# Recommender embedding head: multi-hot means, rate lookup, linear layer

A Trainium2 kernel in raw Bass, and a series of changes to it. Each change is traced through the code, then its result is given.

The batch is handled in four quarters of 512 columns, and the 0/1 inputs of each quarter, apart from the last 10 director rows, stream in as 10 slabs of 8 chunks through a five-slot raw ring and a two-slot bf16 ring, converted half by the vector engine and half by the scalar engine. Each multi-hot weight is split once into three bf16 parts, and a slot of ones beside them lets the same matmuls also produce the row sums, so that each multi-hot group fills two PSUM banks: high and middle parts in one, sums and low part in the other. The scalar engine copies the finished banks into `him` and `slo`, the vector engine takes reciprocals of the sums, and the tensor engine applies the linear layer to the copies. The vector engine scales each multi-hot group's linear result by its reciprocal and adds it into `out_sb`, which the sync engine stores. All engines run unsynchronized except for counting semaphores, whose thresholds in the quarter loops are mostly multiples of the quarter index plus an offset.

## The reference

~~~python
import numpy as np
import jax
import jax.numpy as jnp
def _softmax(x, axis=-1):
    return jax.nn.softmax(x, axis=axis)
def _gelu(x):
    return jax.nn.gelu(x, approximate=True)
def _silu(x):
    return jax.nn.silu(x)
def _sigmoid(x):
    return jax.nn.sigmoid(x)
def _layernorm(x, axis=-1, eps=1e-05):
    m = jnp.mean(x, axis=axis, keepdims=True)
    v = jnp.var(x, axis=axis, keepdims=True)
    return (x - m) / jnp.sqrt(v + eps)
def _scatter_add(tgt, idx, src, axis=0):
    return tgt.at[idx].add(src)
def _segment_sum(src, seg, n):
    return jax.ops.segment_sum(src, seg, n)
kernel_name = 'mk_rec_standalone_d1_rec_r8_39cea7'
def setup_inputs(seed: int=0):
    np.random.seed(seed)
    _w = jnp.asarray
    def _rec_inputs():
        import jax
        import jax.numpy as jnp
        _rk = jax.random.key(seed)
        r_rate_idx = jax.random.randint(jax.random.fold_in(_rk, 1), (2048,), 0, 6, jnp.int32)
        r_genre_idx = jax.random.randint(jax.random.fold_in(_rk, 2), (2048, 25), 0, 2, jnp.int32)
        r_director_idx = jax.random.randint(jax.random.fold_in(_rk, 3), (2048, 2186), 0, 2, jnp.int32)
        r_actors_idx = jax.random.randint(jax.random.fold_in(_rk, 4), (2048, 8030), 0, 2, jnp.int32)
        return (r_rate_idx, r_genre_idx, r_director_idx, r_actors_idx)
    r_rate_idx, r_genre_idx, r_director_idx, r_actors_idx = _rec_inputs()
    def _L0_rec_setup():
        import jax, jax.numpy as jnp
        import numpy as np
        NUM_RATE, NUM_GENRE, NUM_DIRECTOR, NUM_ACTOR = (6, 25, 2186, 8030)
        EMB_DIM = 64
        B = 2048
        def _multihot_emb(idx_int, W):
            x = idx_int.astype(jnp.float32)
            emb = jnp.einsum('bv,ev->be', x, W)
            return emb / jnp.sum(x, axis=1, keepdims=True)
        key = jax.random.key(seed)
        ks = jax.random.split(key, 10)
        rate_idx = jax.random.randint(ks[0], (B,), 0, NUM_RATE)
        genre_idx = jax.random.randint(ks[1], (B, NUM_GENRE), 0, 2)
        director_idx = jax.random.randint(ks[2], (B, NUM_DIRECTOR), 0, 2)
        actors_idx = jax.random.randint(ks[3], (B, NUM_ACTOR), 0, 2)
        emb_rate = jax.random.normal(ks[4], (NUM_RATE, EMB_DIM), jnp.float32)
        W_genre = jax.random.normal(ks[5], (EMB_DIM, NUM_GENRE), jnp.float32) / np.sqrt(NUM_GENRE)
        W_director = jax.random.normal(ks[6], (EMB_DIM, NUM_DIRECTOR), jnp.float32) / np.sqrt(NUM_DIRECTOR)
        W_actor = jax.random.normal(ks[7], (EMB_DIM, NUM_ACTOR), jnp.float32) / np.sqrt(NUM_ACTOR)
        W_lin = jax.random.normal(ks[8], (EMB_DIM, 4 * EMB_DIM), jnp.float32) / np.sqrt(4 * EMB_DIM)
        b_lin = jax.random.normal(ks[9], (EMB_DIM,), jnp.float32) * 0.01
        return {'rate_idx': rate_idx, 'genre_idx': genre_idx, 'director_idx': director_idx, 'actors_idx': actors_idx, 'emb_rate': emb_rate, 'W_genre': W_genre, 'W_director': W_director, 'W_actor': W_actor, 'W_lin': W_lin, 'b_lin': b_lin}
    _L0_rec_all = _L0_rec_setup()
    _L0_rec_in = {k: v for k, v in _L0_rec_all.items() if k in ('emb_rate', 'W_genre', 'W_director', 'W_actor', 'W_lin', 'b_lin')}
    del _L0_rec_all
    return {'r_rate_idx': r_rate_idx, 'r_genre_idx': r_genre_idx, 'r_director_idx': r_director_idx, 'r_actors_idx': r_actors_idx, 'L0_rec_emb_rate': _L0_rec_in['emb_rate'], 'L0_rec_W_genre': _L0_rec_in['W_genre'], 'L0_rec_W_director': _L0_rec_in['W_director'], 'L0_rec_W_actor': _L0_rec_in['W_actor'], 'L0_rec_W_lin': _L0_rec_in['W_lin'], 'L0_rec_b_lin': _L0_rec_in['b_lin']}
def reference(r_rate_idx, r_genre_idx, r_director_idx, r_actors_idx, L0_rec_emb_rate, L0_rec_W_genre, L0_rec_W_director, L0_rec_W_actor, L0_rec_W_lin, L0_rec_b_lin):
    import jax
    import jax.numpy as jnp
    def _L0_rec_ref(rate_idx, genre_idx, director_idx, actors_idx, emb_rate, W_genre, W_director, W_actor, W_lin, b_lin):
        import jax, jax.numpy as jnp
        import numpy as np
        NUM_RATE, NUM_GENRE, NUM_DIRECTOR, NUM_ACTOR = (6, 25, 2186, 8030)
        EMB_DIM = 64
        B = 2048
        def _multihot_emb(idx_int, W):
            x = idx_int.astype(jnp.float32)
            emb = jnp.einsum('bv,ev->be', x, W)
            return emb / jnp.sum(x, axis=1, keepdims=True)
        rate_emb = emb_rate[rate_idx]
        genre_emb = _multihot_emb(genre_idx, W_genre)
        director_emb = _multihot_emb(director_idx, W_director)
        actors_emb = _multihot_emb(actors_idx, W_actor)
        feats = jnp.concatenate((rate_emb, genre_emb, director_emb, actors_emb), axis=1)
        return jnp.einsum('bf,ef->be', feats, W_lin) + b_lin
    y = _L0_rec_ref(r_rate_idx, r_genre_idx, r_director_idx, r_actors_idx, L0_rec_emb_rate, L0_rec_W_genre, L0_rec_W_director, L0_rec_W_actor, L0_rec_W_lin, L0_rec_b_lin)
    return y
_drawn_inputs = setup_inputs
def setup_inputs(seed=0):
    import zlib
    import numpy as np
    out = dict(_drawn_inputs(seed))
    spreads = {}
    factors = {'L0_rec_W_director': 64.0, 'L0_rec_W_actor': 200.0}
    for name, (base, spread) in spreads.items():
        noise = np.random.default_rng([zlib.crc32(name.encode()), seed]).standard_normal(out[name].shape)
        drawn = base * np.exp(spread * noise) if base else spread * noise
        out[name] = jnp.asarray(drawn.astype(out[name].dtype))
    for name, factor in factors.items():
        out[name] = (out[name] * factor).astype(out[name].dtype)
    return out
~~~

## The kernel

This version passes the check below.

~~~python
from contextlib import ExitStack
import concourse.bass as bass
from concourse import mybir
ALU = mybir.AluOpType
ACT = mybir.ActivationFunctionType
AX_X = mybir.AxisListType.X
BF16 = mybir.dt.bfloat16
F32 = mybir.dt.float32
I32 = mybir.dt.int32
U32 = mybir.dt.uint32
P = 128
E = 64
RATES, GENRES, DIRECTORS, ACTORS = 6, 25, 2186, 8030
BATCH = 2048
NQ = 4
COLS = BATCH // NQ
DIR_CHUNKS = DIRECTORS // P
DIR_TAIL = DIRECTORS - DIR_CHUNKS * P
ACT_CHUNKS = ACTORS // P
ACT_TAIL = ACTORS - ACT_CHUNKS * P
GENRE_AT = 96
CHUNKS = DIR_CHUNKS + 1 + ACT_CHUNKS
SLAB = 8
HALF = SLAB // 2
SLABS = CHUNKS // SLAB
SHARED = DIR_CHUNKS
assert CHUNKS % SLAB == 0 and ACT_TAIL <= GENRE_AT and GENRE_AT + GENRES <= P and DIR_CHUNKS == 2 * SLAB + 1
W_GENRE, W_DIRTAIL, W_STREAM = 0, 1, 2
WSLOTS = W_STREAM + CHUNKS
W_FIRST = W_STREAM + DIR_CHUNKS
PIECE = 16
W_PIECES = [(0, 10), (10, W_FIRST)] + [(at, min(at + PIECE, WSLOTS)) for at in range(W_FIRST, WSLOTS, PIECE)]
XRING = 5
BRING = 2
assert SLABS % XRING == 0 and SLABS % BRING == 0
WORDS = HALF * COLS // 2
FORBIDDEN = 0xFFFFFFFF ^ 0x3F803F80
GEN, DIR, ACTR = 0, 1, 2
def rec_head(nc, x_stream, x_dirtail, rate, w_all, emb_rate_t, w_lin_t, bias, out_t):
    with ExitStack() as ctx:
        def sb(name, shape, dt):
            return ctx.enter_context(nc.sbuf_tensor(name, shape, dt))
        def bank(name):
            return ctx.enter_context(nc.psum_tensor(name, [P, COLS], F32))
        def sem(name):
            return ctx.enter_context(nc.semaphore(name))
        x_raw = sb("x_raw", [P, XRING, 2, HALF * COLS], I32)
        x_bf = sb("x_bf", [P, BRING, 2, HALF * COLS], BF16)
        w32 = sb("w32", [P, WSLOTS, E], F32)
        w_parts = sb("w_parts", [P, WSLOTS, 4, E], BF16)
        tail_raw = sb("tail_raw", [DIR_TAIL, COLS], I32)
        tail_bf = sb("tail_bf", [DIR_TAIL, COLS], BF16)
        rate_i = sb("rate_i", [RATES, COLS], I32)
        onehot = sb("onehot", [RATES, COLS], F32)
        rate_wrap = sb("rate_wrap", [RATES, COLS], F32)
        row_no_i = sb("row_no_i", [RATES, 1], I32)
        row_no = sb("row_no", [RATES, 1], F32)
        emb_t = sb("emb_t", [E, RATES], F32)
        lin_rate = sb("lin_rate", [E, E], F32)
        lin_twice = sb("lin_twice", [P, 3, E], F32)
        lin_low = sb("lin_low", [P, 3, E], F32)
        rate_table = sb("rate_table", [RATES, E], F32)
        bias_sb = sb("bias_sb", [E, 1], F32)
        products = sb("products", [P, 2, 2, COLS], F32)
        him = products[:, 0]
        slo = products[:, 1]
        w_rest = products[:, :, :, :].rearrange("p a b n -> p a (b n)").rearrange("p a (s e) -> p a s e", e=E)
        inv = sb("inv", [E, 2, COLS], F32)
        term = sb("term", [E, COLS], F32)
        out_sb = sb("out_sb", [E, COLS], F32)
        seen = sb("seen", [P, 2, WORDS], U32)
        worst = sb("worst", [P, 1], F32)
        ones_f = sb("ones_f", [P, 1], F32)
        wide = sb("wide", [1, 1], I32)
        dir_hm, dir_sl = bank("dir_hm"), bank("dir_sl")
        gen_hm, gen_sl = bank("gen_hm"), bank("gen_sl")
        act_hm, act_sl = bank("act_hm"), bank("act_sl")
        lin0, lin1 = bank("lin0"), bank("lin1")
        landed = [[sem(f"x_landed_{r}_{h}") for h in range(2)] for r in range(XRING)]
        w_landed = [sem(f"w_landed_{i}") for i in range(2)]
        tail_landed, rate_landed, small_landed = sem("tail_landed"), sem("rate_landed"), sem("small_landed")
        conv = [sem("conv_by_vector"), sem("conv_by_scalar")]
        checked = sem("checked")
        used = sem("slabs_used")
        hi_done, rest_done, mid_done, lo_done = sem("hi_done"), sem("rest_done"), sem("mid_done"), sem("lo_done")
        tail_conv, tail_seen = sem("tail_conv"), sem("tail_seen")
        zeroed = sem("zeroed")
        pool_step = sem("pool_step")
        rate_step = sem("rate_step")
        onehot_ready = sem("onehot_ready")
        table_mm, table_ready = sem("table_mm"), sem("table_ready")
        dir_mm, gen_mm = sem("dir_mm"), sem("gen_mm")
        copied = sem("products_copied")
        sums_copied = sem("sums_copied")
        inverted = sem("sums_inverted")
        lin_mm = sem("linear_mm")
        merged = sem("merged")
        term_ready = sem("term_ready")
        out_done = sem("out_done")
        or_step, verdict_mm, verdict = sem("or_step"), sem("verdict_mm"), sem("verdict")
        block = ctx.enter_context(nc.Block())
        first_cols = W_FIRST * E
        @block.sync
        def _(sp):
            sp.dma_start(w32[:, 0:W_FIRST, :].rearrange("p s e -> p (s e)"), w_all[:, 0:first_cols]).then_inc(w_landed[0], 16)
            sp.dma_start(tail_raw[:, :], x_dirtail[:, 0:COLS]).then_inc(tail_landed, 16)
            sp.dma_start(rate_i[:, :], rate[:, 0:COLS].broadcast_to([RATES, COLS])).then_inc(rate_landed, 16)
            sp.dma_start(w32[:, W_FIRST:, :].rearrange("p s e -> p (s e)"), w_all[:, first_cols:]).then_inc(w_landed[1], 16)
            for r in range(XRING):
                for h in range(2):
                    sp.dma_start(x_raw[:, r, h, :], x_stream[r, h]).then_inc(landed[r][h], 16)
            def refill(q, s):
                for h in range(2):
                    sp.wait_ge(conv[h], q * SLABS + s + 1)
                    sp.dma_start(x_raw[:, s % XRING, h, :],
                                 x_stream[bass.ds(q * SLABS + s + XRING, 1), h].rearrange("s p n -> (s p) n")
                                 ).then_inc(landed[s % XRING][h], 16)
            def store(q):
                sp.wait_ge(merged, 4 * q + 4)
                sp.dma_start(out_t[:, bass.ds(q * COLS, COLS)], out_sb[:, :]).then_inc(out_done, 16)
            with sp.Fori(0, NQ - 1) as q:
                for s in range(SLABS):
                    refill(q, s)
                store(q)
                sp.wait_ge(tail_conv, q + 1)
                sp.dma_start(tail_raw[:, :], x_dirtail[:, bass.ds((q + 1) * COLS, COLS)]).then_inc(tail_landed, 16)
                sp.wait_ge(onehot_ready, q + 1)
                sp.dma_start(rate_i[:, :], rate[:, bass.ds((q + 1) * COLS, COLS)].broadcast_to([RATES, COLS])
                             ).then_inc(rate_landed, 16)
            for s in range(SLABS - XRING):
                refill(NQ - 1, s)
            store(NQ - 1)
            sp.wait_ge(out_done, 16 * NQ)
        @block.gpsimd
        def _(pool):
            nc.gpsimd.memset(w_parts[:, :, 2, :], 1.0).then_inc(pool_step, 1)
            pool.wait_ge(pool_step, 1)
            nc.gpsimd.memset(w_parts[GENRE_AT:P, W_STREAM + SHARED, 2, :], 0.0).then_inc(pool_step, 1)
            pool.wait_ge(pool_step, 2)
            for start in range(0, GENRE_AT, 32):
                nc.gpsimd.memset(w_parts[start:start + 32, W_GENRE, 2, :], 0.0).then_inc(pool_step, 1)
                pool.wait_ge(pool_step, 3 + start // 32)
            nc.gpsimd.memset(ones_f[:, :], 1.0).then_inc(pool_step, 1)
            pool.wait_ge(pool_step, 6)
            nc.gpsimd.memset(lin_low[0:E, :, :], 0.0).then_inc(pool_step, 1)
            pool.wait_ge(pool_step, 7)
            nc.gpsimd.iota(row_no_i[:, :], [[0, 1]], base=0, channel_multiplier=1).then_inc(pool_step, 1)
            pool.wait_ge(pool_step, 8)
            nc.gpsimd.tensor_copy(row_no[:, :], row_no_i[:, :]).then_inc(pool_step, 1)
            pool.wait_ge(pool_step, 9)
            for q in range(NQ):
                pool.wait_ge(rate_landed, 16 * q + 16)
                if q >= 1:
                    pool.wait_ge(lin_mm, 4 * q)
                nc.gpsimd.tensor_copy(onehot[:, :], rate_i[:, :]).then_inc(rate_step, 1)
                pool.wait_ge(rate_step, 4 * q + 1)
                nc.gpsimd.tensor_scalar(rate_wrap[:, :], onehot[:, :], 0.0, float(RATES), ALU.is_lt, ALU.mult).then_inc(rate_step, 1)
                pool.wait_ge(rate_step, 4 * q + 2)
                nc.gpsimd.tensor_tensor(onehot[:, :], onehot[:, :], rate_wrap[:, :], ALU.add).then_inc(rate_step, 1)
                pool.wait_ge(rate_step, 4 * q + 3)
                nc.gpsimd.tensor_scalar(rate_wrap[:, :], onehot[:, :], 0.0, float(RATES - 1), ALU.max, ALU.min).then_inc(rate_step, 1)
                pool.wait_ge(rate_step, 4 * q + 4)
                nc.gpsimd.tensor_scalar(onehot[:, :], rate_wrap[:, :], row_no[:, 0:1], None, ALU.is_equal).then_inc(onehot_ready, 1)
        def group_copy(bank_hm, bank_sl, slot):
            nc.scalar.copy(slo[:, slot, :], bank_sl[:, :]).then_inc(sums_copied, 1)
            nc.scalar.copy(him[:, slot, :], bank_hm[:, :]).then_inc(copied, 1)
        @block.scalar
        def _(act):
            small = [(emb_t[:, :], emb_rate_t), (lin_rate[:, :], w_lin_t[0:E, :]), (bias_sb[:, :], bias)]
            for g in range(3):
                rows = w_lin_t[(g + 1) * E:(g + 2) * E, :]
                small += [(lin_twice[0:E, g, :], rows), (lin_twice[E:P, g, :], rows), (lin_low[E:P, g, :], rows)]
            for dst, src in small:
                act.dma_start(dst, src).then_inc(small_landed, 16)
            def piece_mid(i):
                lo, hi = W_PIECES[i]
                act.wait_ge(rest_done, i + 1)
                nc.scalar.copy(w_parts[:, lo:hi, 1, :], w_rest[:, i % 2, 0:hi - lo, :]).then_inc(mid_done, 1)
            for i, (lo, hi) in enumerate(W_PIECES):
                act.wait_ge(w_landed[int(lo >= W_FIRST)], 16)
                nc.scalar.copy(w_parts[:, lo:hi, 0, :], w32[:, lo:hi, :]).then_inc(hi_done, 1)
                if i >= 1:
                    piece_mid(i - 1)
            piece_mid(len(W_PIECES) - 1)
            with act.Fori(0, NQ) as q:
                act.wait_ge(tail_landed, 16 * q + 16)
                act.wait_ge(dir_mm, q)
                act.wait_ge(tail_seen, q)
                nc.scalar.copy(tail_bf[:, :], tail_raw[:, :]).then_inc(tail_conv, 1)
                for s in range(SLABS):
                    act.wait_ge(landed[s % XRING][1], (q * (SLABS // XRING) + s // XRING + 1) * 16)
                    if s >= BRING:
                        act.wait_ge(used, q * SLABS + s - BRING + 1)
                        act.wait_ge(checked, q * SLABS + s - BRING + 1)
                    else:
                        act.wait_ge(used, q * SLABS)
                        act.wait_ge(checked, q * SLABS)
                    nc.scalar.copy(x_bf[:, s % BRING, 1, :], x_raw[:, s % XRING, 1, :]).then_inc(conv[1], 1)
                    if s == 4:
                        act.wait_ge(dir_mm, q + 1)
                        act.wait_ge(lin_mm, 4 * q)
                        act.wait_ge(inverted, 3 * q)
                        group_copy(dir_hm, dir_sl, 0)
                        act.wait_ge(gen_mm, q + 1)
                        group_copy(gen_hm, gen_sl, 1)
                act.wait_ge(used, (q + 1) * SLABS)
                act.wait_ge(lin_mm, 4 * q + 2)
                act.wait_ge(inverted, 3 * q + 1)
                group_copy(act_hm, act_sl, 0)
        @block.vector
        def _(dve):
            nc.vector.memset(seen[:, :, :], 0).then_inc(zeroed, 1)
            def piece_lo(i):
                lo, hi = W_PIECES[i]
                dve.wait_ge(mid_done, i + 1)
                nc.vector.tensor_tensor(w_parts[:, lo:hi, 3, :], w_rest[:, i % 2, 0:hi - lo, :], w_parts[:, lo:hi, 1, :],
                                        ALU.subtract).then_inc(lo_done, 1)
            for i, (lo, hi) in enumerate(W_PIECES):
                dve.wait_ge(hi_done, i + 1)
                if i >= 2:
                    dve.wait_ge(lo_done, i - 1)
                nc.vector.tensor_tensor(w_rest[:, i % 2, 0:hi - lo, :], w32[:, lo:hi, :], w_parts[:, lo:hi, 0, :],
                                        ALU.subtract).then_inc(rest_done, 1)
                if i >= 1:
                    piece_lo(i - 1)
            piece_lo(len(W_PIECES) - 1)
            dve.wait_ge(zeroed, 1)
            dve.wait_ge(table_mm, 1)
            nc.vector.tensor_copy(rate_table[:, :], lin0[0:RATES, 0:E]).then_inc(table_ready, 1)
            def add_term(q, order, bank_lin, slot, group):
                dve.wait_ge(lin_mm, 4 * q + order + 1)
                dve.wait_ge(inverted, 3 * q + group)
                nc.vector.tensor_tensor(term[:, :], bank_lin[0:E, :], inv[:, slot, :], ALU.mult).then_inc(term_ready, 1)
                dve.wait_ge(term_ready, 3 * q + group)
                dve.wait_ge(merged, 4 * q + order)
                nc.vector.tensor_tensor(out_sb[:, :], out_sb[:, :], term[:, :], ALU.add).then_inc(merged, 1)
            with dve.Fori(0, NQ) as q:
                dve.wait_ge(tail_conv, q + 1)
                dve.wait_ge(checked, q * SLABS)
                tail_seen_words = seen[0:DIR_TAIL, 0, 0:COLS // 2]
                nc.vector.tensor_tensor(tail_seen_words, tail_seen_words, tail_bf[:, :].bitcast(U32),
                                        ALU.bitwise_or).then_inc(tail_seen, 1)
                dve.wait_ge(tail_seen, q + 1)
                for s in range(SLABS):
                    dve.wait_ge(landed[s % XRING][0], (q * (SLABS // XRING) + s // XRING + 1) * 16)
                    if s >= BRING:
                        dve.wait_ge(used, q * SLABS + s - BRING + 1)
                    else:
                        dve.wait_ge(used, q * SLABS)
                    dve.wait_ge(checked, q * SLABS + s)
                    nc.vector.tensor_copy(x_bf[:, s % BRING, 0, :], x_raw[:, s % XRING, 0, :]).then_inc(conv[0], 1)
                    dve.wait_ge(conv[0], q * SLABS + s + 1)
                    nc.vector.tensor_tensor(seen[:, 0, :], seen[:, 0, :], x_bf[:, s % BRING, 0, :].bitcast(U32), ALU.bitwise_or)
                    dve.wait_ge(conv[1], q * SLABS + s + 1)
                    nc.vector.tensor_tensor(seen[:, 1, :], seen[:, 1, :], x_bf[:, s % BRING, 1, :].bitcast(U32),
                                            ALU.bitwise_or).then_inc(checked, 1)
                    if s == 5:
                        dve.wait_ge(sums_copied, 3 * q + 1)
                        dve.wait_ge(merged, 4 * q)
                        nc.vector.reciprocal(inv[:, 0, :], slo[0:E, 0, :]).then_inc(inverted, 1)
                        dve.wait_ge(sums_copied, 3 * q + 2)
                        nc.vector.reciprocal(inv[:, 1, :], slo[0:E, 1, :]).then_inc(inverted, 1)
                    if s == 6:
                        dve.wait_ge(lin_mm, 4 * q + 1)
                        dve.wait_ge(small_landed, 16 * 12)
                        dve.wait_ge(out_done, 16 * q)
                        nc.vector.tensor_scalar(out_sb[:, :], lin1[0:E, :], bias_sb[:, 0:1], None, ALU.add).then_inc(merged, 1)
                        add_term(q, 1, lin0, 0, 1)
                    if s == 7:
                        add_term(q, 2, lin1, 1, 2)
                dve.wait_ge(sums_copied, 3 * q + 3)
                nc.vector.reciprocal(inv[:, 0, :], slo[0:E, 0, :]).then_inc(inverted, 1)
                add_term(q, 3, lin0, 0, 3)
            dve.wait_ge(checked, NQ * SLABS)
            nc.vector.tensor_tensor(seen[:, 0, :], seen[:, 0, :], seen[:, 1, :], ALU.bitwise_or).then_inc(or_step, 1)
            dve.wait_ge(or_step, 1)
            nc.vector.tensor_scalar(seen[:, 1, :], seen[:, 0, :], FORBIDDEN, None, ALU.bitwise_and).then_inc(or_step, 1)
            dve.wait_ge(or_step, 2)
            nc.vector.tensor_reduce(worst[:, :], seen[:, 1, :], AX_X, ALU.max).then_inc(or_step, 1)
            dve.wait_ge(verdict_mm, 1)
            nc.vector.tensor_scalar(wide[:, :], lin1[0:1, 0:1], 0.0, None, ALU.is_gt).then_inc(verdict, 1)
        @block.tensor
        def _(pe):
            def group_mm(slot, rhs, bank_hm, bank_sl, start, rows=P):
                nc.tensor.matmul(bank_hm[:, :], w_parts[0:rows, slot, 0:2, :].rearrange("p a e -> p (a e)"), rhs,
                                 start=start, stop=False, skip_group_check=True)
                return nc.tensor.matmul(bank_sl[:, :], w_parts[0:rows, slot, 2:4, :].rearrange("p a e -> p (a e)"), rhs,
                                        start=start, stop=False, skip_group_check=True)
            def chunk(s, j):
                return x_bf[:, bass.ds(s % BRING, 1), j // HALF, (j % HALF) * COLS:(j % HALF + 1) * COLS].rearrange("p s n -> p (s n)")
            def slot_mm(s, j, banks, start=False):
                hm, sl = banks
                w_hm = w_parts[:, bass.ds(s * SLAB + j + W_STREAM, 1), 0:2, :].rearrange("p s a e -> p (s a e)")
                w_sl = w_parts[:, bass.ds(s * SLAB + j + W_STREAM, 1), 2:4, :].rearrange("p s a e -> p (s a e)")
                nc.tensor.matmul(hm[:, :], w_hm, chunk(s, j), start=start, stop=False, skip_group_check=True)
                return nc.tensor.matmul(sl[:, :], w_sl, chunk(s, j), start=start, stop=False, skip_group_check=True)
            def slab_mm(q, s, banks, first=False):
                for j in range(SLAB):
                    if j % HALF == 0:
                        pe.wait_ge(conv[j // HALF], q * SLABS + s + 1)
                    last = slot_mm(s, j, banks, first and j == 0)
                last.then_inc(used, 1)
                return last
            def linear(g, bank_lin, slot):
                nc.tensor.matmul(bank_lin[0:E, :], lin_twice[:, g, :], him[:, slot, :], start=True, stop=False)
                return nc.tensor.matmul(bank_lin[0:E, :], lin_low[:, g, :], slo[:, slot, :], start=False, stop=True)
            pe.wait_ge(small_landed, 16 * 12)
            nc.tensor.matmul(lin0[0:RATES, 0:E], emb_t[:, :], lin_rate[:, :], start=True, stop=True).then_inc(table_mm, 1)
            pe.wait_ge(pool_step, 7)
            pe.wait_ge(lo_done, len(W_PIECES))
            pe.wait_ge(mid_done, len(W_PIECES))
            pe.wait_ge(hi_done, len(W_PIECES))
            pe.wait_ge(table_ready, 1)
            director, actor, genre = (dir_hm, dir_sl), (act_hm, act_sl), (gen_hm, gen_sl)
            with pe.Fori(0, NQ) as q:
                pe.wait_ge(tail_conv, q + 1)
                group_mm(W_DIRTAIL, tail_bf[:, :], *director, True, DIR_TAIL)
                with pe.Fori(0, 2) as s:
                    slab_mm(q, s, director)
                pe.wait_ge(conv[0], q * SLABS + 3)
                slot_mm(2, 0, director).then_inc(dir_mm, 1)
                group_mm(W_GENRE, chunk(2, 1), *genre, True).then_inc(gen_mm, 1)
                pe.wait_ge(copied, 3 * q)
                slot_mm(2, 1, actor, True)
                for j in range(2, SLAB):
                    if j == HALF:
                        pe.wait_ge(conv[1], q * SLABS + 3)
                    last = slot_mm(2, j, actor)
                last.then_inc(used, 1)
                with pe.Fori(3, 6) as s:
                    slab_mm(q, s, actor)
                pe.wait_ge(merged, 4 * q)
                pe.wait_ge(onehot_ready, q + 1)
                nc.tensor.matmul(lin1[0:E, :], rate_table[:, :], onehot[:, :],
                                 start=True, stop=True).then_inc(lin_mm, 1)
                pe.wait_ge(copied, 3 * q + 1)
                linear(DIR, lin0, 0).then_inc(lin_mm, 1)
                slab_mm(q, 6, actor)
                pe.wait_ge(merged, 4 * q + 1)
                pe.wait_ge(copied, 3 * q + 2)
                linear(GEN, lin1, 1).then_inc(lin_mm, 1)
                with pe.Fori(7, SLABS) as s:
                    slab_mm(q, s, actor)
                pe.wait_ge(merged, 4 * q + 2)
                pe.wait_ge(copied, 3 * q + 3)
                linear(ACTR, lin0, 0).then_inc(lin_mm, 1)
            pe.wait_ge(or_step, 3)
            pe.wait_ge(merged, 4 * NQ)
            nc.tensor.matmul(lin1[0:1, 0:1], worst[:, :], ones_f[:, :], start=True, stop=True).then_inc(verdict_mm, 1)
def _layout(a, np):
    x = np.zeros((CHUNKS * P, BATCH), a["r_actors_idx"].dtype)
    full_d, full_a = DIR_CHUNKS * P, ACT_CHUNKS * P
    x[0:full_d] = a["r_director_idx"][:, 0:full_d].T
    x[full_d:full_d + ACT_TAIL] = a["r_actors_idx"][:, full_a:].T
    x[full_d + GENRE_AT:full_d + GENRE_AT + GENRES] = a["r_genre_idx"].T
    x[full_d + P:] = a["r_actors_idx"][:, 0:full_a].T
    x = x.reshape(SLABS, 2, HALF, P, NQ, COLS).transpose(4, 0, 1, 3, 2, 5)
    stream = np.ascontiguousarray(x).reshape(NQ * SLABS, 2, P, HALF * COLS)
    w = np.zeros((WSLOTS, P, E), a["L0_rec_W_actor"].dtype)
    w[W_GENRE, GENRE_AT:GENRE_AT + GENRES] = a["L0_rec_W_genre"].T
    w[W_DIRTAIL, 0:DIR_TAIL] = a["L0_rec_W_director"][:, full_d:].T
    w[W_STREAM:W_STREAM + DIR_CHUNKS] = a["L0_rec_W_director"][:, 0:full_d].T.reshape(DIR_CHUNKS, P, E)
    w[W_STREAM + SHARED, 0:ACT_TAIL] = a["L0_rec_W_actor"][:, full_a:].T
    w[W_STREAM + SHARED + 1:] = a["L0_rec_W_actor"][:, 0:full_a].T.reshape(ACT_CHUNKS, P, E)
    return {
        "x_stream": stream,
        "x_dirtail": np.ascontiguousarray(a["r_director_idx"][:, full_d:].T),
        "rate": a["r_rate_idx"].reshape(1, BATCH),
        "w_all": np.ascontiguousarray(w.transpose(1, 0, 2)).reshape(P, WSLOTS * E),
        "emb_rate_t": np.ascontiguousarray(a["L0_rec_emb_rate"].T),
        "w_lin_t": np.ascontiguousarray(a["L0_rec_W_lin"].T),
        "bias": a["L0_rec_b_lin"].reshape(E, 1),
    }
def kernel(**inputs):
    import numpy as np
    import concourse.bacc as bacc
    from concourse.bass_utils import run_bass_kernel_spmd
    laid = _layout({k: np.asarray(v) for k, v in inputs.items()}, np)
    nc = bacc.Bacc("TRN2", target_bir_lowering=False, num_devices=1)
    args = {k: nc.dram_tensor(k, v.shape, mybir.dt.from_np(v.dtype), kind="ExternalInput").ap() for k, v in laid.items()}
    out_t = nc.dram_tensor("out_t", (E, BATCH), F32, kind="ExternalOutput").ap()
    rec_head(nc, out_t=out_t, **args)
    result = run_bass_kernel_spmd(nc, [laid], core_ids=[0])
    return result.results[0]["out_t"].T
~~~

## The check

Each version is built for the chip and then run in the instruction-level simulator with its race detector on. The run must end, and the outputs must be finite and agree with the reference within bounds. A version can fail by a data race (a PSUM bank conflict among them), a semaphore race, a deadlock, NaN or inf, wrong values, a read of memory that it has not written, or a refusal by the build. The simulator fills memory that was never written with NaN and refuses most reads of bytes that still belong to an earlier tile.

## Change 1, to the kernel above

~~~diff
--- before.py
+++ after.py
@@ -268,8 +268,8 @@
                         add_term(q, 1, lin0, 0, 1)
                     if s == 7:
                         add_term(q, 2, lin1, 1, 2)
-                dve.wait_ge(sums_copied, 3 * q + 3)
-                nc.vector.reciprocal(inv[:, 0, :], slo[0:E, 0, :]).then_inc(inverted, 1)
+                dve.wait_ge(used, (q + 1) * SLABS)
+                nc.vector.reciprocal(inv[:, 0, :], act_sl[0:E, :]).then_inc(inverted, 1)
                 add_term(q, 3, lin0, 0, 3)
             dve.wait_ge(checked, NQ * SLABS)
             nc.vector.tensor_tensor(seen[:, 0, :], seen[:, 0, :], seen[:, 1, :], ALU.bitwise_or).then_inc(or_step, 1)
~~~

The last reciprocal of each quarter now waits on `used` and reads the PSUM bank `act_sl` directly, instead of waiting on `sums_copied` and reading `slo`. Two things are to be checked: whether the next quarter's `start=True` matmul into `act_sl` is ordered after this reciprocal, and whether the vector read and the scalar copy of `act_sl` may safely go unordered with each other.

The matmul that restarts `act_sl` is `slot_mm(2, 1, actor, True)`, behind `pe.wait_ge(conv[0], q * SLABS + 3)`. SLABS is 10, so in quarter q+1 that asks for 10q+13, the vector engine's third conversion there. The vector engine reaches that conversion only past `add_term(q, 3, lin0, 0, 3)`, whose wait on `inverted` is 3q+3, the increment of this reciprocal. The restart is ordered.

The scalar engine's `group_copy(act_hm, act_sl, 0)` waits for `used` at 10(q+1), `lin_mm` at 4q+2 and `inverted` at 3q+1. That last count is the first reciprocal under `s == 5`; the changed one raises `inverted` to 3q+3. The changed reciprocal's own wait is `used` at 10(q+1), and the vector engine's latest wait on scalar work is `conv[1]` at 10q+10, raised before that copy.

So the tenth `used` increment can release both engines onto one bank, 64 partitions on one side and 128 on the other. The Trainium skill's page "PSUM — Partial Sum Buffer" forbids two engines in one bank and 32-partition quadrant at once, two reads included, and the hardware does not arbitrate. The two reads of `act_sl` race.

Verdict: it fails with a data race.

Result: the version failed with a data race.

~~~text
PsumBankConflict: PSUM bank conflict (core 0): Activation READ(act_sl) and the earlier DVE READ(act_sl) both use PSUM bank 5, partitions 0-31, and nothing orders them: the earlier instruction is DVE instruction #53 and engine Activation is only synchronized with DVE instructions through #50. Two engines may not access one 2048-byte PSUM bank within the same 32-partition quadrant at the same time, reads included and whether or not their bytes overlap (here partitions 0-63 on DVE and 0-127 on Activation): the bank is one single-ported RAM per partition and the hardware does not arbitrate. On trn2 the NEFF runs to completion and NRT reports TRAINIUM_NC_ERROR_TYPE_PSUM_COLLISION (NRT_EXEC_COMPLETED_WITH_ERR, code 1004), a colliding read can return corrupted data and a colliding Activation or DVE write is mostly dropped; measured for every pairing of a PE write, an Activation read or write and a DVE read or write in one block, clean across quadrants and across banks. Order the two with a semaphore wait, or put them on different banks. (neuron-cc's scheduler fences such pairs, in a pass concourse does not run; Tile serializes the accesses to each PSUM bank.)
[cut]
~~~

## Change 2, to the kernel above

~~~diff
--- before.py
+++ after.py
@@ -91,7 +91,6 @@
         table_mm, table_ready = sem("table_mm"), sem("table_ready")
         dir_mm, gen_mm = sem("dir_mm"), sem("gen_mm")
         copied = sem("products_copied")
-        sums_copied = sem("sums_copied")
         inverted = sem("sums_inverted")
         lin_mm = sem("linear_mm")
         merged = sem("merged")
@@ -161,9 +160,9 @@
                 nc.gpsimd.tensor_scalar(rate_wrap[:, :], onehot[:, :], 0.0, float(RATES - 1), ALU.max, ALU.min).then_inc(rate_step, 1)
                 pool.wait_ge(rate_step, 4 * q + 4)
                 nc.gpsimd.tensor_scalar(onehot[:, :], rate_wrap[:, :], row_no[:, 0:1], None, ALU.is_equal).then_inc(onehot_ready, 1)
-        def group_copy(bank_hm, bank_sl, slot):
-            nc.scalar.copy(slo[:, slot, :], bank_sl[:, :]).then_inc(sums_copied, 1)
-            nc.scalar.copy(him[:, slot, :], bank_hm[:, :]).then_inc(copied, 1)
+        def group_copy(act, bank_hm, bank_sl, slot):
+            nc.scalar.copy(him[:, slot, :], bank_hm[:, :])
+            nc.scalar.copy(slo[:, slot, :], bank_sl[:, :]).then_inc(copied, 1)
         @block.scalar
         def _(act):
             small = [(emb_t[:, :], emb_rate_t), (lin_rate[:, :], w_lin_t[0:E, :]), (bias_sb[:, :], bias)]
@@ -199,14 +198,12 @@
                     if s == 4:
                         act.wait_ge(dir_mm, q + 1)
                         act.wait_ge(lin_mm, 4 * q)
-                        act.wait_ge(inverted, 3 * q)
-                        group_copy(dir_hm, dir_sl, 0)
+                        group_copy(act, dir_hm, dir_sl, 0)
                         act.wait_ge(gen_mm, q + 1)
-                        group_copy(gen_hm, gen_sl, 1)
+                        group_copy(act, gen_hm, gen_sl, 1)
                 act.wait_ge(used, (q + 1) * SLABS)
                 act.wait_ge(lin_mm, 4 * q + 2)
-                act.wait_ge(inverted, 3 * q + 1)
-                group_copy(act_hm, act_sl, 0)
+                group_copy(act, act_hm, act_sl, 0)
         @block.vector
         def _(dve):
             nc.vector.memset(seen[:, :, :], 0).then_inc(zeroed, 1)
@@ -254,12 +251,11 @@
                     dve.wait_ge(conv[1], q * SLABS + s + 1)
                     nc.vector.tensor_tensor(seen[:, 1, :], seen[:, 1, :], x_bf[:, s % BRING, 1, :].bitcast(U32),
                                             ALU.bitwise_or).then_inc(checked, 1)
-                    if s == 5:
-                        dve.wait_ge(sums_copied, 3 * q + 1)
-                        dve.wait_ge(merged, 4 * q)
-                        nc.vector.reciprocal(inv[:, 0, :], slo[0:E, 0, :]).then_inc(inverted, 1)
-                        dve.wait_ge(sums_copied, 3 * q + 2)
-                        nc.vector.reciprocal(inv[:, 1, :], slo[0:E, 1, :]).then_inc(inverted, 1)
+                    if s == 4:
+                        dve.wait_ge(dir_mm, q + 1)
+                        nc.vector.reciprocal(inv[:, 0, :], dir_sl[0:E, :]).then_inc(inverted, 1)
+                        dve.wait_ge(gen_mm, q + 1)
+                        nc.vector.reciprocal(inv[:, 1, :], gen_sl[0:E, :]).then_inc(inverted, 1)
                     if s == 6:
                         dve.wait_ge(lin_mm, 4 * q + 1)
                         dve.wait_ge(small_landed, 16 * 12)
@@ -268,8 +264,8 @@
                         add_term(q, 1, lin0, 0, 1)
                     if s == 7:
                         add_term(q, 2, lin1, 1, 2)
-                dve.wait_ge(sums_copied, 3 * q + 3)
-                nc.vector.reciprocal(inv[:, 0, :], slo[0:E, 0, :]).then_inc(inverted, 1)
+                dve.wait_ge(used, (q + 1) * SLABS)
+                nc.vector.reciprocal(inv[:, 0, :], act_sl[0:E, :]).then_inc(inverted, 1)
                 add_term(q, 3, lin0, 0, 3)
             dve.wait_ge(checked, NQ * SLABS)
             nc.vector.tensor_tensor(seen[:, 0, :], seen[:, 0, :], seen[:, 1, :], ALU.bitwise_or).then_inc(or_step, 1)
@@ -321,6 +317,7 @@
                 slot_mm(2, 0, director).then_inc(dir_mm, 1)
                 group_mm(W_GENRE, chunk(2, 1), *genre, True).then_inc(gen_mm, 1)
                 pe.wait_ge(copied, 3 * q)
+                pe.wait_ge(inverted, 3 * q)
                 slot_mm(2, 1, actor, True)
                 for j in range(2, SLAB):
                     if j == HALF:
~~~

All three reciprocals now read the PSUM sum banks directly, `sums_copied` disappears, `group_copy` signals `copied` once after both copies, and the tensor engine gains an `inverted` wait. Two things are to be checked: whether every restart of `dir_sl`, `gen_sl` and `act_sl` is ordered after the reciprocal reading it, and whether each `copied` count guarantees that the unsignalled `him` copy has also landed.

Quarter q+1 restarts `dir_sl` and `gen_sl` after quarter q's slab 9, whose matmuls waited for `conv[0]` at 10q+10. The vector engine makes that conversion after `add_term(q, 2, lin1, 1, 2)`, which waited for `inverted` at 3q+2, both reciprocals under `s == 4`. `act_sl` restarts behind `pe.wait_ge(inverted, 3 * q)`. The restarts are ordered.

`copied` still rises three times a quarter. The `him` copy stands in front of the signalled `slo` copy on ScalarE's queue, strict FIFO by the Trainium skill's page "PSUM — Partial Sum Buffer". This place does not decide.

A third does. At `s == 4` the scalar engine raises `conv[1]` to 10q+5, waits for `dir_mm` at q+1 and `lin_mm` at 4q, then copies `dir_hm` and `dir_sl`. The vector engine's latest wait on scalar work is that same `conv[1]`, raised before the copies; then it waits for `dir_mm` at q+1 and reads `dir_sl`. Neither read waits for the other, and the same page counts two engines' reads of one bank and quadrant as a collision. `gen_sl` and `act_sl` repeat the pair later, so `dir_sl` is met first.

Verdict: it fails with a data race.

Result: the version failed with a data race.

~~~text
PsumBankConflict: PSUM bank conflict (core 0): DVE READ(dir_sl) and the earlier Activation READ(dir_sl) both use PSUM bank 1, partitions 0-31, and nothing orders them: the earlier instruction is Activation instruction #32 and engine DVE is only synchronized with Activation instructions through #30. Two engines may not access one 2048-byte PSUM bank within the same 32-partition quadrant at the same time, reads included and whether or not their bytes overlap (here partitions 0-127 on Activation and 0-63 on DVE): the bank is one single-ported RAM per partition and the hardware does not arbitrate. On trn2 the NEFF runs to completion and NRT reports TRAINIUM_NC_ERROR_TYPE_PSUM_COLLISION (NRT_EXEC_COMPLETED_WITH_ERR, code 1004), a colliding read can return corrupted data and a colliding Activation or DVE write is mostly dropped; measured for every pairing of a PE write, an Activation read or write and a DVE read or write in one block, clean across quadrants and across banks. Order the two with a semaphore wait, or put them on different banks. (neuron-cc's scheduler fences such pairs, in a pass concourse does not run; Tile serializes the accesses to each PSUM bank.)
[cut]
~~~

## Change 3, to the kernel above

~~~diff
--- before.py
+++ after.py
@@ -321,6 +321,7 @@
                 slot_mm(2, 0, director).then_inc(dir_mm, 1)
                 group_mm(W_GENRE, chunk(2, 1), *genre, True).then_inc(gen_mm, 1)
                 pe.wait_ge(copied, 3 * q)
+                pe.wait_ge(inverted, 3 * q)
                 slot_mm(2, 1, actor, True)
                 for j in range(2, SLAB):
                     if j == HALF:
~~~

The tensor engine now also waits for `inverted` to reach `3 * q` before the first actor matmul of each quarter. Two things are to be checked: whether the vector engine can bring `inverted` to `3 * q` without any tensor-engine work issued after this wait, and whether `inverted` rises exactly three times per quarter, so that the threshold names the previous quarter's last reciprocal.

The last reciprocal of quarter q−1 waits for `sums_copied` at 3q. The scalar engine raises that once the first reciprocal of quarter q−1 is done, `used` is 10q and `lin_mm` is 4(q−1)+2, and the vector engine's own steps before it ask for `lin_mm` up to 4(q−1)+3, from `linear(GEN, lin1, 1)`. All the tensor work named is of quarter q−1, issued ahead of the new wait. Moreover `pe.wait_ge(conv[0], q * SLABS + 3)` stands earlier in the same quarter, and the vector engine makes that conversion only past the previous quarter's `add_term(q, 3, lin0, 0, 3)`, which waited for `inverted` at exactly this count. For q = 0 the threshold is 0. No circle forms.

`inverted` rises twice under `s == 5` and once after the slab loop: 3, 6, 9 and 12 over the four quarters. Quarter q's own first reciprocal follows the s = 5 conversion, which needs `used` at 10q+4, and slab 3's matmuls come after the new wait. So `inverted` stands at exactly 3q there, a count that includes the previous quarter's last reciprocal. The wait is met and the matmuls keep their order.

Verdict: it passes the check.

Result: the version passed the check.
